# A change to a kernel

A Trainium2 kernel in raw Bass. Each change is traced through the code before it is run; then its result is given, and at the end why.

## The inputs

From the reference program:

~~~python
kernel_name = 'mk_gnn_preln_d2_gnn_r16_6123b6'
~~~

The reference program's inputs, by name, type and shape:

~~~text
x: float32 [3125, 256]
src: int32 [100000]
dst: int32 [100000]
edge_weight: float32 [100000]
L0_gnn_W1: float32 [256, 256]
L0_gnn_b1: float32 [256]
L0_gnn_g1: float32 [256]
L0_gnn_be1: float32 [256]
L0_gnn_W2: float32 [256, 256]
L0_gnn_b2: float32 [256]
L0_gnn_g2: float32 [256]
L0_gnn_be2: float32 [256]
L0_gnn_Wp: float32 [256, 256]
L0_gnn_bp: float32 [256]
L1_gnn_W1: float32 [256, 512]
L1_gnn_attn_l1: float32 [8, 64]
L1_gnn_attn_r1: float32 [8, 64]
L1_gnn_W2: float32 [512, 256]
L1_gnn_attn_l2: float32 [1, 256]
L1_gnn_attn_r2: float32 [1, 256]
~~~

## The kernel

This version passes the check below. Parts that the changes do not touch are left out, as marked.

~~~python
from contextlib import ExitStack
import concourse.bass as bass
from concourse import mybir
F32 = mybir.dt.float32
I32 = mybir.dt.int32
BF16 = mybir.dt.bfloat16
F8 = mybir.dt.float8e4
ALU = mybir.AluOpType
ACT = mybir.ActivationFunctionType
AX = mybir.AxisListType.X
P = 128
N = 3125
NB = 25
NP = NB * P
LAST = N - (NB - 1) * P
E = 100000
CH = 256
# ... lines 18 to 20 left out
JH = J // 2
EH = P * JH
NS = E // CH + NB
# ... lines 24 to 27 left out
BIG = 1.0e30
EPS = 1e-5
SPLIT = 13
# ... lines 31 to 36 stand in the diff
SB = 16
NSL = 13
SL0 = 8
# ... lines 40 to 56 left out
        self.sem, self.n, self.at = sem, 0, {}
    def inc(self, name=None):
        self.n += 1
        if name is not None:
            self.at[name] = self.n
        return self.sem, 1
    def last(self):
        return self.sem, self.n
# ... lines 65 to 74 left out
for b_ in ORDER:
    i_ = 0 if b_ == NB - 1 else b_ // 4
# ... lines 77 to 101 left out
for i_, g_ in enumerate(g_ for g_ in range(NG) if g_ not in OWN):
# ... lines 103 to 116 left out
for i_ in range(6):
    JOBS.setdefault(9 + 4 * i_, []).append(("fold", i_))
    JOBS.setdefault(49 + 4 * i_, []).append(("count", i_))
for i_ in range(3):
    JOBS.setdefault(33 + 4 * i_, []).append(("neg", i_))
for i_ in range(6):
    JOBS.setdefault(113 + i_, []).append(("turned", i_ // 3, i_ % 3))
for i_ in range(2):
# ... lines 125 to 131 left out
def program(nc, x, src, dst, ew, w1, b1, g1, be1, w2, b2, g2, be2, wp, bp,
            gw1, al1, ar1, gw2, al2, ar2, out):
    ctx = ExitStack()
    with ctx:
        def sb(name, shape, dt=F32):
            return ctx.enter_context(nc.sbuf_tensor(name, shape, dt))
        def sem(name):
            return ctx.enter_context(nc.semaphore(name))
# ... lines 140 to 156 left out
        a4 = sb("a4", [P, 2080])
        a5 = sb("a5", [P, 1792])
        src_n = sb("src_n", [P, J], I32)
        dst_n = sb("dst_n", [P, J], I32)
        mid = sb("mid", [P, 2 * J + 2048])
# ... lines 162 to 168 stand in the diff
        at_end = sb("at_end", [4, P], I32)
        wts = sb("wts", [P, 4384])
        w1s, w2s, wps = (wts[:, 512 * i:512 * (i + 1)].rearrange("p (k n) -> p k n", k=2) for i in range(3))
# ... lines 172 to 174 left out
        iota = sb("iota", [P, P])
# ... lines 176 to 183 left out
        pidx = sb("pidx", [P, 1])
        kidx = sb("kidx", [P, 1])
        small = sb("small", [P, 512])
# ... lines 187 to 193 stand in the diff
        mv = sb("mv", [P, NB, 2])
        rstd = sb("rstd", [P, NB])
        nmr = sb("nmr", [P, NB])
        nmu = sb("nmu", [P, NB])
        mhalf = sb("mhalf", [P, 1])
        mzero = sb("mzero", [P, 1])
        elr = sb("elr", [P, NB, 16])
        den = sb("den", [P, NB, 8])
        sidx = sb("sidx", [P, NB], I32)
# ... lines 203 to 207 left out
        bnd = sb("bnd", [1, 3], I32)
        bsrc = sb("bsrc", [P, NB])
        bcol = sb("bcol", [P, 8])
        bmax = sb("bmax", [8, 1])
        tbl = sb("tbl", [P, 3, 200], BF16)
        ps = ctx.enter_context(nc.psum_tensor("ps", [P, 8 * 512], F32))
# ... lines 214 to 219 stand in the diff
        def bc(ap, shape):
            return ap.to_broadcast(shape)
        def col(ap, w):
            return bc(ap.rearrange("p (k o) -> p k o", o=1), [P, ap.shape[1], w])
        def every(ap, n):
            return bc(ap.rearrange("p (o d) -> p o d", o=1), [P, n, ap.shape[1]])
# ... lines 226 to 229 left out
        hb = oh[:, :, :, :].rearrange("p a b c -> p a (b c)")
# ... lines 231 to 234 left out
        last = a3[0:1, 5500:5500 + 3 * P].bitcast(I32)
# ... lines 236 to 270 left out
        sti = a6[:, 1564:1564 + J].bitcast(I32)
        trb = [a4[:, o:o + 448].bitcast(BF16).rearrange("p (g e) -> p g e", e=P) for o in (0, 448)]
        rows2f = a6[:, 0:3072]
        rows2 = rows2f.bitcast(I32).rearrange("p (k u w) -> p k u w", k=4, u=2)
        rf2 = a4[:, 896:1920].rearrange("p (k w) -> p k w", k=4)
        ytw, ytf = a6[:, 0:256], a6[:, 256:512]
        temp = a1[:, 0:TB, :]
        obb = a1f[:, TB * D:TB * D + 2560].bitcast(BF16).rearrange("p (u n) -> p u n", u=2)
        obo = a1f[:, TB * D + 2560:TB * D + 3840].bitcast(F8).rearrange("p (u n) -> p u n", u=2)
# ... lines 280 to 285 stand in the diff
        etmp = a3[:, 0:4096].rearrange("p (u n) -> p u n", n=512)
        feat2 = a0[:, 0:NB * (D + 1)].rearrange("p (b w) -> p b w", w=D + 1)
        mpiece = [a0[:, 6425:6425 + PC], a0[:, 6425 + PC:6425 + 2 * PC], a3[:, 0:PC]]
        msmall = a4[:, 0:HX]
# ... lines 290 to 293 left out
        src2 = a1f[:, 2100:2100 + J].bitcast(I32)
# ... lines 295 to 308 left out
        def ysl(slot, K=2):
# ... lines 310 to 325 left out
        ot_in = {H: [sem(f"ot{H}_in{u}") for u in range(OT[H])] for H in (8, 1)}
        bnd_in, bsrc_in = sem("bnd_in"), sem("bsrc_in")
        gh_in = [sem(f"gh_in{r}") for r in range(NR)]
        ex_in = [sem(f"ex_in{q}") for q in range(8)]
        out_done = sem("out_done")
        consts = sem("consts")
# ... lines 332 to 337 left out
        hist_mm = sem("hist_mm")
        pe_turn, act_y = sem("pe_turn"), sem("act_y")
# ... lines 340 to 351 stand in the diff
        SCALED = {}
        for number_, steps_ in ((1, CONV1), (2, CONV2)):
            for t_ in sorted(steps_):
# ... lines 355 to 367 stand in the diff
                e.wait_ge(*V.last())
                e.tensor_copy(small[:, 32:32 + NB], smalli[:, 32:32 + NB]).then_inc(*V.inc())
                e.wait_ge(*V.last())
                e.tensor_tensor(small[:, 64:64 + NB], small[:, 32:32 + NB], ioc[:, 0:NB], ALU.add).then_inc(*V.inc())
                cmp = small[:, 128:128 + 24 * n].rearrange("p (k b) -> p k b", k=n)
                e.wait_ge(*V.last())
                e.tensor_tensor(cmp, col(sio[:, 0:n], 24), bc(small[:, 65:65 + 24].rearrange("p (o b) -> p o b", o=1), [P, n, 24]),
                                ALU.is_ge).then_inc(*V.inc())
                bs, cs, nbs = (small[:, o + 8 * i:o + 8 * i + n] for i in range(3))
# ... lines 377 to 379 left out
                e.tensor_scalar(nbs, bs, -128.0, None, ALU.mult).then_inc(*V.inc())
                e.tensor_tensor(cs, sio[:, 0:n], bs, ALU.subtract).then_inc(*V.inc())
                e.wait_ge(*V.last())
                e.tensor_scalar(cs, cs, float(top - 1), None, ALU.min).then_inc(*V.inc())
                e.wait_ge(*V.last())
                e.tensor_copy(smalli[:, ci:ci + n], cs).then_inc(*V.inc(name))
            def fold(g, at, k, i, n, c, H):
                e.wait_ge(*V.last())
                e.tensor_tensor(ftmp[:, 0:n], g[:, k, 0:n], at[:, i, :], ALU.mult).then_inc(*V.inc())
                e.wait_ge(*V.last())
                e.tensor_reduce(g[:, k, c:c + H], ftmp[:, 0:n].rearrange("p (h d) -> p h d", h=H), AX, ALU.add).then_inc(*V.inc())
# ... lines 391 to 444 left out
            e.tensor_copy(at_end[:, :], bank(4)[0:4, 2 * P:3 * P]).then_inc(*V.inc("regs"))
# ... lines 446 to 495 left out
            def job(name):
# ... lines 497 to 554 left out
                elif kind == "neg":
# ... lines 556 to 559 left out
                    elif name[1] == 1:
                        e.wait_ge(*V.last())
                        e.tensor_scalar(negh[:, :], negh[:, :], BIG, -BIG, ALU.mult, ALU.add).then_inc(*V.inc())
                        e.tensor_scalar(negt[:, :], negt[:, :], BIG, -BIG, ALU.mult, ALU.add).then_inc(*V.inc())
                    else:
# ... lines 565 to 567 left out
                        for c in (0, JH):
                            e.tensor_tensor_scan(firstm[:, c:c + JH], negh[:, c:c + JH], negh[:, c:c + JH], 0.0, ALU.add, ALU.min).then_inc(*V.inc())
                            e.tensor_tensor_scan(lastm[:, c:c + JH][:, ::-1], negt[:, c:c + JH][:, ::-1], negt[:, c:c + JH][:, ::-1], 0.0,
                                                 ALU.add, ALU.min).then_inc(*V.inc("row ends"))
                elif kind == "pas":
                    e.wait_ge(pe_prep, PREP["pas"])
                    e.tensor_copy(pas[:, :, :], mp[1][0:8, :].rearrange("p (w n) -> p w n", w=2)).then_inc(*V.inc("pas"))
                    e.memset(cte[:, 0:1], -BIG).then_inc(*V.inc("ends"))
                elif kind == "count":
                    if name[1] == 0:
                        e.wait_ge(*V.last())
                        e.memset(cnt, 0.0).then_inc(*V.inc())
                        e.tensor_scalar(small[:, 32:32 + NB], ioc[:, 0:NB], float(P), -0.5, ALU.mult, ALU.add).then_inc(*V.inc("thresholds"))
                    for b in (1 + 2 * name[1], 2 + 2 * name[1]):
                        e.wait_ge(*V.last())
                        e.tensor_scalar(junk1, dst_n[:, :], float(P * b), None, ALU.is_lt, ALU.add, accum_out=small[:, b:b + 1]).then_inc(*V.inc())
                elif kind == "counts":
                    e.wait_ge(counts_act, NB - SPLIT)
                    e.wait_ge(*V.last())
                    e.tensor_scalar(small[:, SPLIT:NB], small[:, 64 + SPLIT:64 + NB], float(J), 0.5, ALU.add, ALU.mult).then_inc(*V.inc("counts"))
                elif kind == "plan":
# ... lines 589 to 594 stand in the diff
                    if part == 0:
                        if w == 0:
                            e.wait_ge(src_in, 48)
# ... lines 598 to 601 left out
                        e.tensor_scalar(sti, src_n[:, :], (127, 7)[w], None, (ALU.bitwise_and, ALU.arith_shift_right)[w]).then_inc(*V.inc())
                        e.wait_ge(*V.last())
                        e.tensor_copy(o, sti).then_inc(*V.inc(("parts", w)))
                    else:
# ... lines 606 to 608 left out
                        for g in range(g0, g1_):
                            m = min(P, J - P * g)
                            e.tensor_copy(trb[w][0:m, g, :], mp[1][0:m, P * (g - g0):P * (g - g0 + 1)]).then_inc(*V.inc(name))
# ... lines 612 to 614 left out
                elif kind == "srci":
                    e.wait_ge(pe_prep, PREP[name])
                    e.tensor_copy(srci[:, name[1], :], mp[1][:, :]).then_inc(*V.inc(name))
                elif kind == "rf2 dst":
                    e.wait_ge(*V.last())
                    for i in range(4):
                        e.tensor_scalar(rf2[:, i, :].rearrange("p (u w) -> p u w", u=2), rows2[:, i, :, P:2 * P],
# ... lines 622 to 632 stand in the diff
                h = hb[:, o % 4, :]
                if name == "stats":
                    e.wait_ge(pe_product, NB * (number - 1) + o + 1)
# ... lines 636 to 640 left out
                elif name == "gelu":
                    e.wait_ge(scaled, SCALED[number, "stats", o])
                    e.scalar_tensor_tensor(out=h, in0=h, scalar=nmu[:, b:b + 1], in1=vec[:, ib + 1, :], op0=ALU.add, op1=ALU.mult).then_inc(*V.inc())
                    e.wait_ge(*V.last())
                    e.scalar_tensor_tensor(out=h, in0=h, scalar=rstd[:, b:b + 1], in1=vec[:, ib + 2, :],
                                           op0=ALU.mult, op1=ALU.add).then_inc(*V.inc(("h", number, o)))
# ... lines 647 to 723 left out
            def tables(H, el_sb, r):
# ... lines 725 to 734 left out
                e.wait_ge(*V.last())
                e.tensor_copy(tv[2], r).then_inc(*V.inc(("look", H)))
            def found(H, i, to):
# ... lines 738 to 744 stand in the diff
            def border():
                t = a0[:, 9800:10000].rearrange("p (h b) -> p h b", h=8)
                e.tensor_tensor(t, elr[:, :, 0:8].rearrange("p b h -> p h b"), bc(bsrc[:, :].rearrange("p (o b) -> p o b", o=1), [P, 8, NB]),
# ... lines 748 to 750 left out
            def er_sweeps(pause):
# ... lines 752 to 764 left out
                e.tensor_reduce(bmax[:, :], mp[0][0:8, 384:512], AX, ALU.max).then_inc(*V.inc())
                e.tensor_tensor_scan(cte[:, 1:2 * P + 1], pas[:, 0, :], mp[0][0:8, 0:2 * P], -BIG, ALU.add, ALU.max).then_inc(*V.inc("er ct"))
# ... lines 767 to 769 left out
                e.scalar_tensor_tensor(out=bmax[:, :], in0=bmax[:, :], scalar=0.2, in1=bmax[:, :], op0=ALU.mult, op1=ALU.max).then_inc(*V.inc())
# ... lines 771 to 782 left out
            def leaky(u, c0, c1):
# ... lines 784 to 829 left out
            def first_half():
# ... lines 831 to 844 left out
                for i in range(LOOKS_A):
                    g, q, m, _ = LOOKUPS[8][i]
# ... lines 847 to 849 left out
                    else:
                        for _ in steps:
                            pass
                        found(8, i, small[:, 400:432].rearrange("p (t h) -> p t h", h=8))
                        e.wait_ge(*V.last())
                        n = JH - j0
                        e.tensor_copy(elv[:, 8 * j0:8 * JH], small[:, 400:400 + 8 * n]).then_inc(*V.inc())
                        e.tensor_tensor(ers[1][:, 0:8 * (m - n)], ers[1][:, 0:8 * (m - n)], small[:, 400 + 8 * n:400 + 8 * m], ALU.add).then_inc(*V.inc())
# ... lines 858 to 860 left out
                        next(steps, None)
                for _ in leaky(0, 292, JH):
# ... lines 863 to 870 stand in the diff
                n = (i - LOOKS_A) % 4
                t = foundb[(i - LOOKS_A) // 4 % 2]
                found(8, i, t[:, 32 * n:32 * n + 8 * m].rearrange("p (t h) -> p t h", h=8))
                if n == 3 or i == len(LOOKUPS[8]) - 1:
                    to = 16 * g + q + m - JH
                    w = 32 * n + 8 * m
                    o = ers[1][:, 8 * to - w:8 * to]
                    e.wait_ge(*V.last())
                    e.tensor_tensor(o, o, t[:, 0:w], ALU.add).then_inc(*V.inc())
                    found_to[0] = to
# ... lines 881 to 892 left out
            def source_block(g):
                m = min(16, J - 16 * g)
                e.tensor_tensor(ohh2[SRC_AT[g]][:, 0:m, :], every(iotab[:, 0:NB], m), col(hib2[:, 16 * g:16 * g + m], NB), ALU.is_equal).then_inc(*V.inc())
            def attention2():
# ... lines 897 to 963 left out
                def output(i):
                    u = 4 * (i % 2)
                    b0, n, p = (4 * i, 4, P) if i >= 0 else (NB - 1, 1, SMALL)
                    acc = ps[0:p, 512 * u:512 * (u + n)].rearrange("p (j w) -> p j w", j=n)
# ... lines 968 to 972 left out
                    for j in range(n):
                        b = b0 + j
                        e.scalar_tensor_tensor(out=xres[0:p, b, :], in0=acc[:, j, 0:D], scalar=deg[0:p, b:b + 1], in1=xres[0:p, b, :],
                                               op0=ALU.mult, op1=ALU.add).then_inc(*V.inc(("out", i)))
# ... lines 977 to 993 left out
            first_half()
            for i in AFTER[-1]:
# ... lines 996 to 1013 stand in the diff
                    for i in range(n):
                        e.wait_ge(ex_in[(s + i) % 8], 16 * (s // 8 + 1))
                    e.tensor_copy(exps_ps[:, s % 8:s % 8 + n, :], exb[:, s % 8:s % 8 + n, :]).then_inc(head_ex, 1)
# ... lines 1017 to 1032 stand in the diff
            e.wait_ge(*V.last())
            for name, b in HEADS2:
                u = 2 * (b % 4)
# ... lines 1036 to 1043 left out
                if name == "elu":
                    e.tensor_tensor(blk, blk, col(den[:, b, :], 64), ALU.mult).then_inc(*V.inc())
# ... lines 1046 to 1056 left out
        LOOK = {8: (4, 256), 1: (16, 32)}
        LOOKUPS = {}
        for H, groups in GROUPS.items():
            LOOKUPS[H] = []
            for g in groups:
                jn = min(16, J - 16 * g)
                for q in range(0, jn, LOOK[H][0]):
                    LOOKUPS[H].append((g, q, min(LOOK[H][0], jn - q), q + LOOK[H][0] >= jn))
        LOOK0 = {8: 0, 1: len(LOOKUPS[8])}
        SEAT = {H: {g_: k_ for k_, g_ in enumerate(groups)} for H, groups in GROUPS.items()}
        LOOKS_A = sum(16 * g + q < JH for g, q, _, _ in LOOKUPS[8])
        ER_AT = 6
# ... lines 1069 to 1078 stand in the diff
            own = Steps(act_own)
            junk_a = yt[:, :, :].rearrange("p u n -> p (u n)")
            sgn = small[:, 208:208 + NSL]
            e.wait_ge(consts, NCONST)
            e.wait_ge(pe_prep, PREP["bcast chunks 2"])
            for k in range(1, NSL, 2):
                e.activation(junk_a[:, 0:N1], pbig[2][:, 0:N1], ACT.Sign, bias=sioh[:, k:k + 1], scale=-1.0, accum_out=sgn[:, k:k + 1]).then_inc(*own.inc())
                e.wait_ge(*own.last())
                e.activation(smalli[:, k:k + 1], sgn[:, k:k + 1], ACT.Copy, bias=N1 / 2, scale=0.5).then_inc(act_chunks, 1)
                e.activation(small[:, 128 + k:129 + k], sgn[:, k:k + 1], ACT.Copy, bias=N1 / 2, scale=0.5).then_inc(act_chunks, 1)
            e.wait_ge(x_in[0], 16)
            for b in range(NB):
                if b == 12:
                    e.wait_ge(x_in[1], 32)
                e.wait_ge(*own.last())
                e.activation(junk_a[:, 0:D], xres[:, b, :], ACT.Copy, accum_out=mv[:, b, 0:1]).then_inc(*own.inc())
            e.wait_ge(*own.last())
            e.activation(nmu[:, :], mv[:, :, 0], ACT.Copy, scale=-1.0 / D).then_inc(act_stat, 1)
            e.wait_ge(act_stat, 1)
            for b in range(NB):
                if b:
                    e.wait_ge(act_stat, b + 1)
                e.activation(junk_a[:, 0:D], xres[:, b, :], ACT.Square, bias=nmu[:, b:b + 1], accum_out=mv[:, b, 1:2]).then_inc(act_stat, 1)
# ... lines 1102 to 1111 left out
            ends = e.alloc_register("pair_end")
# ... lines 1113 to 1130 left out
            for number, steps in ((1, CONV1), (2, CONV2)):
                for t in range(max(steps) + 1):
# ... lines 1133 to 1145 left out
                    for name, o in steps[t]:
# ... lines 1147 to 1164 left out
                        elif name == "keep":
# ... lines 1166 to 1171 left out
                            e.activation(staged[:, u, :].rearrange("p (h w) -> p h w", w=65)[:, :, 0:64],
                                         bank(7).rearrange("p (h w) -> p h w", w=64), ACT.Copy).then_inc(act_keep, 1)
                    if number == 1:
                        for name in JOBS.get(t, ()):
                            if name[0] == "count":
                                if name[1] == 0:
                                    e.wait_ge(*V("thresholds"))
                                for b in (SPLIT + 2 * name[1], SPLIT + 2 * name[1] + 1):
                                    if b > SPLIT:
                                        e.wait_ge(counts_act, b - SPLIT)
                                    e.activation(junk_act, dst_n[:, :], ACT.Sign, bias=small[:, 32 + b:33 + b], scale=-1.0,
                                                 accum_out=small[:, 64 + b:65 + b]).then_inc(counts_act, 1)
            def exps(u):
                hf = JH * 4
# ... lines 1186 to 1205 stand in the diff
                    u = 2 * (b % 4)
                    e.wait_ge(*V("elu", b))
# ... lines 1208 to 1212 left out
                elif name == "keep":
                    pb = bank(PB3[b % 4])
                    e.wait_ge(pe_heads2, b + 1)
                    e.activation(feat2[:, b, 0:D], pb[:, 0:D], ACT.Copy).then_inc(act_heads2, 1)
                    e.activation(elr[:, b, 0:2], pb[:, D:D + 2], ACT.Copy).then_inc(act_heads2, 1)
            def node_row(k):
                w = min(512, NP - 512 * k)
                e.wait_ge(rows2_mm, 2 * NTH2[k] - 1)
                e.activation(rows_d[0][:, 512 * k:512 * k + w], bank(4 * (k % 2))[:, 0:w], ACT.Copy).then_inc(act_rows, 1)
            node_row(6)
            for t, (i, hi) in enumerate(TILES2):
# ... lines 1224 to 1227 left out
                e.activation(c, c, ACT.Exp, bias=els[:, 1, hi:hi + 1]).then_inc(act_coef, 1)
        def tensor(e):
# ... lines 1230 to 1269 left out
            for s in range(S):
# ... lines 1271 to 1290 left out
                e.matmul(ps[:, bass.ds(c, W2)].rearrange("p (k d) -> p k d", k=2), lo, mvr[:, b % RB, g, 2:4, :, z], start=False, stop=True,
                         skip_group_check=True)
                e.matmul(ps[:, bass.ds(c, WC)], lo, mvr[:, b % RB, g, 0, :, z], start=False, stop=True, skip_group_check=True)
                e.matmul(ps[:, bass.ds(c, WC)], lo, mvr[:, b % RB, g, 1, :, z], start=False, stop=True,
                         skip_group_check=True).then_inc(slot_done, 1)
# ... lines 1296 to 1299 left out
            def dense(number, t):
# ... lines 1301 to 1314 left out
                acc = [bank(2 * (i % 2) + f) for f in range(2)]
# ... lines 1316 to 1319 left out
                for f in range(2):
                    m = e.matmul(acc[f].rearrange("p (x d) -> p x d", x=8), X[:, hi, P * f:P * (f + 1)], a, start=(hi == 0), stop=end,
                                 skip_group_check=True)
# ... lines 1323 to 1419 left out
            e.matmul(mp[0][:, 0:NB], ones[:, :], deg[:, :], start=True, stop=True).then_inc(pe_prep, 1)
            e.matmul(mp[0][:, 32:32 + NB], upper[:, :], deg[:, :], start=True, stop=True).then_inc(pe_prep, 1)
# ... lines 1422 to 1429 left out
            def look(H, i):
                W = H * NB
                per, stride = LOOK[H]
                g, q, m, _ = LOOKUPS[H][i]
# ... lines 1434 to 1440 stand in the diff
                    e.wait_ge(*V("look", H))
# ... lines 1442 to 1448 stand in the diff
                        e.matmul(pp[:, k, 0:W], ot[0:100, 16 * P + P * c:16 * P + P * (c + 1)], nbf[0:100, (q + k) % 4, :], start=True, stop=False)
                    for z in range(3):
                        t = e.matmul(pp[:, k, 0:W], ot[:, (q + k) * P:(q + k + 1) * P], tbl[:, z, 0:W], start=(H == 1 and z == 0), stop=(z == 2))
                t.then_inc(pe_look, 1)
            def carry(u):
                e.wait_ge(V.sem, V.at["max col", u])
                for w in range(2):
                    t = e.transpose(mp[0][0:8, P * w:P * (w + 1)], heads(fvs)[:, 0 if w else JH - 1, :], ident[:, :])
# ... lines 1457 to 1463 left out
            def first_half():
                for i in range(LOOKS_A):
                    look(8, i)
                    if i == MARK["er col"] + 2:
# ... lines 1468 to 1470 left out
                        e.transpose(mp[0][0:8, 384:512], bcol[:, :], ident[:, :]).then_inc(pe_carry, 1)
# ... lines 1472 to 1482 left out
            def attention2():
# ... lines 1484 to 1501 left out
                for t, (i, hi) in enumerate(TILES2):
# ... lines 1503 to 1510 left out
                    for j in range(4 if i >= 0 else 1):
                        p = P if i >= 0 else SMALL
# ... lines 1513 to 1528 stand in the diff
                if s == MARK["max col", 1]:
# ... lines 1530 to 1536 stand in the diff
                    e.wait_ge(act_y, TURN[3, name, b] - 1)
                    turn(3, name, b, etmp[:, 2 * (b % 4), :], 4, tp[b % 2])
                elif name == "product":
# ... lines 1540 to 1545 left out
        def gpsimd(e):
            own = Steps(pool_own)
            e.iota(iota[:, :], [[1, P]], base=0, channel_multiplier=0, allow_small_or_imprecise_dtypes=True).then_inc(consts, 1)
            e.iota(iotab[:, :], [[1, P]], base=0, channel_multiplier=0, allow_small_or_imprecise_dtypes=True).then_inc(consts, 1)
# ... lines 1550 to 1566 stand in the diff
            e.memset(ends[:, 1:2], 5000).then_inc(consts, 1)
            e.tensor_scalar(sioh[:, :], sio[:, :], 0.5, None, ALU.add).then_inc(consts, 1)
            e.wait_ge(tab_in, 64)
            for k in range(NSL):
                e.wait_ge(*((act_chunks, k + 1) if k % 2 else V("slot chunks", k)))
                e.indirect_dma_start(out=srows[:, k, :], out_offset=None, in_=tab_d,
                                     in_offset=bass.IndirectOffsetOnAxis(ap=smalli[:, k:k + 1], axis=0)).then_inc(srows_in[k >= SL0], 16)
            def scale(b, mark, n=1):
                r, m, q = (t[:, b:b + n] for t in (rstd, nmu, nmr))
                e.wait_ge(*mark)
                e.tensor_scalar(r, mv[:, b:b + n, 1], EPS, None, ALU.add).then_inc(*own.inc())
                e.tensor_scalar(m, mv[:, b:b + n, 0], -1.0, None, ALU.mult).then_inc(*own.inc())
                e.wait_ge(*own.last())
                e.tensor_tensor(r, r, bc(mhalf[:, :], [P, n]), ALU.pow).then_inc(*own.inc())
                e.wait_ge(*own.last())
                e.tensor_tensor(q, m, r, ALU.mult).then_inc(scaled, 1)
            for b in range(0, NB, GRP):
                r, m, q = (t[:, b:b + GRP] for t in (rstd, nmu, nmr))
                e.wait_ge(act_stat, b + GRP + 1)
                e.tensor_scalar(r, mv[:, b:b + GRP, 1], 1.0 / D, EPS, ALU.mult, ALU.add).then_inc(*own.inc())
                e.wait_ge(*own.last())
                e.tensor_tensor(r, r, bc(mhalf[:, :], [P, GRP]), ALU.pow).then_inc(*own.inc())
                e.wait_ge(*own.last())
                e.tensor_tensor(q, m, r, ALU.mult).then_inc(scaled, 1)
            for t in range(max(CONV1) + 1):
# ... lines 1592 to 1594 left out
                for name in JOBS.get(t, ()):
                    if name == "gather rows2":
                        e.wait_ge(*V("plan2"))
                        e.wait_ge(*V("turned", 1, 2))
                        for k in range(4):
                            e.indirect_dma_start(out=rows2f[:, 768 * k:768 * (k + 1)].bitcast(I32), out_offset=None,
                                                 in_=tab_d.rearrange("(c u) w -> c (u w)", u=2),
                                                 in_offset=bass.IndirectOffsetOnAxis(ap=smalli[:, 67 + k:68 + k], axis=0)).then_inc(rows2_in, 16)
# ... lines 1603 to 1614 left out
            e.wait_ge(*V("look", 8))
            for u in range(4):
                e.wait_ge(st_out[u], 16 * len(range(u, NB, 4)))
            def gather_heads(s):
                r = s % NR
                if s >= NR:
                    e.wait_ge(head_mm, s - NR + 1)
                for k in range(2):
                    e.indirect_dma_start(out=hrows[2 * r + k], out_offset=None, in_=t2,
                                         in_offset=bass.IndirectOffsetOnAxis(ap=srci[:, k, s:s + 1], axis=0)).then_inc(gh_in[r], 16)
# ... lines 1625 to 1633 stand in the diff
            e.wait_ge(*V("mxn clear"))
            for k in ROWS2:
                for b in blocks_of(k):
                    e.indirect_dma_start(out=mxn[:, b:b + 1], out_offset=None, in_=mx_d, in_offset=bass.IndirectOffsetOnAxis(ap=sidx[:, b:b + 1], axis=0),
                                         bounds_check=EP - 1, oob_is_err=False).then_inc(mxn_in[k], 16)
        def sync(e):
            chunk_regs = [e.alloc_register(f"sc{i}") for i in range(4)]
# ... lines 1641 to 1747 left out
            for t in range(max(CONV2) + 2):
# ... lines 1749 to 1760 left out
                for name, o in CONV2.get(t - 1, ()):
# ... lines 1762 to 1768 left out
            AHEAD = max(k for k, i in enumerate(LAST_OF[8]) if i <= AFTER[-1][-1]) + OT[8]
            slot_of = {i: s for s, l in AFTER.items() for i in l}
# ... lines 1771 to 1777 stand in the diff
                for i, (xx, y) in enumerate(((0, hf), (hf, JH * 8))):
                    e.wait_ge(act_exp, 2 * u + i + 1)
                    e.dma_start(exd[:, xx:y], fvs[:, xx:y]).then_inc(exs_out, 16)
            e.wait_ge(*V("look", 8))
# ... lines 1782 to 1785 left out
            for g in range(3, LOOKS_A // 4 + 3):
# ... lines 1787 to 1791 left out
            for s in range(NS):
                q = s % 8
                if s >= 8 and s % 4 == 0:
                    e.wait_ge(head_ex, s // 4 - 1)
                if s % 4 == 0:
                    e.load(chunk_regs, cr[s // P:s // P + 1, s % P:s % P + 4])
                for g in later.get(s, ()):
                    one_hots_back(8, g)
                if s == written:
# ... lines 1801 to 1803 left out
                c = e.snap(chunk_regs[s % 4], min_val=0, max_val=NC - 1)
                e.dma_start(exb[:, q, :], ex_d[bass.ds(c, 1), :, :].rearrange("o p f -> (o p) f")).then_inc(ex_in[q], 16)
# ... lines 1806 to 1811 stand in the diff
                if q >= NPC:
                    e.wait_ge(*V("coefficient", NB * (i + 1) + 5 * k + 4 - 5 * NPC))
                e.dma_start(mpiece[q % NPC].rearrange("p (x n) -> p x n", x=8),
                            mt_d[8 * i:8 * (i + 1), :, 320 * k:320 * (k + 1)].rearrange("x p n -> p x n")).then_inc(mpiece_in[q % NPC], 16)
            e.wait_ge(head_mm, NS)
            for g in range(3):
                one_hots_back(1, g)
            e.wait_ge(*V("look", 1))
# ... lines 1820 to 1865 left out
~~~

## The check

Each version is built for the chip and then run in the instruction-level simulator with its race detector on. The run must end, and the outputs must be finite and agree with the reference within bounds. A version can fail by a data race, a semaphore race, a deadlock, NaN or inf, wrong values, a read of memory that it has not written, or a refusal by the build. The simulator fills memory that was never written with NaN and refuses most reads of bytes that still belong to an earlier tile.

## Change 1, to the kernel above

~~~diff
--- before.py
+++ after.py
@@ -31,6 +31,9 @@
 GRP = 5
 NR = 10
 W1 = 520
+RO = 10
+S0 = 178
+RUNS = 2 * NB
 OT = {8: 3, 1: 4}
 WIN = 4
 S = 1568
@@ -162,7 +165,11 @@
         negh, negt = mid[:, 0:J], mid[:, J:2 * J]
         ndl = mid[:, 2 * J:2 * J + 1024].rearrange("p (u n) -> p u n", u=2)
         srci = mid[:, 2 * J + 1024:].bitcast(I32).rearrange("p (u n) -> p u n", u=2)
-        br = sb("br", [4, P], I32)
+        acc_at = sb("acc_at", [4, P], I32)
+        acc_lim = sb("acc_lim", [4, P], I32)
+        run_endf = sb("run_endf", [1, 64])
+        run_end = sb("run_end", [1, 64], I32)
+        slot_no = sb("slot_no", [4, P])
         cr = sb("cr", [4, P], I32)
         at_tab = sb("at_tab", [NSL, P], I32)
         at_free = sb("at_free", [NSL, 16], I32)
@@ -187,7 +194,6 @@
         smalli = sb("smalli", [P, 80], I32)
         ends = sb("ends", [1, 2], I32)
         oh = sb("oh", [P, 4, 2, P])
-        oht = sb("oht", [P, 2, P])
         exb = sb("exb", [P, 8, 16])
         yt = sb("yt", [P, 2, 512])
         stat = sb("stat", [P, NB, 6])
@@ -214,6 +220,8 @@
         def bank(i):
             return ps[:, 512 * i:512 * (i + 1)]
         pbig = [ps[:, 1024 * i:1024 * (i + 1)] for i in range(3)]
+        def run_sum(r):
+            return pbig[(r + 1) % 2].rearrange("p (u w) -> p u w", u=2)[:, :, 0:W1 // 2]
         tp = [bank(4), bank(5)]
         mp = [bank(6), bank(7)]
         banks = tp + mp
@@ -280,6 +288,8 @@
         staged = a4[:, 0:2080].rearrange("p (u n) -> p u n", n=520)
         hpair = [a3[:, 2 * W1 * i:2 * W1 * (i + 1)] for i in range(6)] + [wts[:, 2 * W1 * i:2 * W1 * (i + 1)] for i in range(4)]
         hrows = [t[:, W1 * k:W1 * (k + 1)] for t in hpair for k in range(2)]
+        run_no = small[0:4, 128:256]
+        ohs = [oh[:, i, :, :] for i in range(4)] + [a4[:, 544 + 256 * i:800 + 256 * i].rearrange("p (k n) -> p k n", k=2) for i in range(RO - 4)]
         foundb = [t.rearrange("p b w -> p (b w)")[:, 0:128] for t in (stat[:, :, :], den[:, :, :])]
         acc1 = a0[:, :]
         a13 = acc1.rearrange("p (b h w) -> p b h w", h=8, w=65)
@@ -340,12 +350,13 @@
         pe_product, pe_project, pe_features, pe_heads2 = (sem(n) for n in ("pe_product", "pe_project", "pe_features", "pe_heads2"))
         act_gelu, act_norm, act_keep, act_exp = (sem(n) for n in ("act_gelu", "act_norm", "act_keep", "act_exp"))
         pe_look, pe_carry = sem("pe_look"), sem("pe_carry")
-        head_oh, head_mm, head_add, head_mul, head_ex = (sem(n) for n in ("head_oh", "head_mm", "head_add", "head_mul", "head_ex"))
+        head_oh, head_mm, head_mul, head_ex = (sem(n) for n in ("head_oh", "head_mm", "head_mul", "head_ex"))
+        acc_ready, acc_out = sem("acc_ready"), sem("acc_out")
         act_elu, act_heads2 = sem("act_elu"), sem("act_heads2")
-        pool_clear, pool_own = sem("pool_clear"), sem("pool_own")
+        pool_own = sem("pool_own")
         act_own = sem("act_own")
         V = Steps(sem("vector_step"))
-        NCONST = 17
+        NCONST = 18
         NACC = [3 if i == 0 else 2 for i in range(DG)]
         def acc_count(number, i):
             return (number - 1) * sum(NACC) + sum(NACC[:i])
@@ -355,13 +366,7 @@
                 for name_, o_ in steps_[t_]:
                     if name_ in ("stats", "residual"):
                         SCALED[number_, name_, o_] = NB // GRP + len(SCALED) + 1
-        def block_of(e, regs, s, table):
-            if s % 4 == 0:
-                k = s // P
-                e.load(regs, table[k:k + 1, s % P:s % P + 4])
-            return e.snap(regs[s % 4], min_val=0, max_val=NB - 1)
         def vector(e):
-            regs = [e.alloc_register(f"vb{i}") for i in range(4)]
             def plan(sh, n, top, o, ci, name):
                 e.wait_ge(*V.last())
                 e.tensor_scalar(smalli[:, 32:32 + NB], smalli[:, 0:NB], sh, None, ALU.arith_shift_right).then_inc(*V.inc())
@@ -589,6 +594,12 @@
                     e.wait_ge(pe_prep, PREP["counts"])
                     e.tensor_copy(smalli[:, 0:NB], mp[1][:, 0:NB]).then_inc(*V.inc("counted"))
                     plan(8, 4, NC, 336, 67, "plan2")
+                    e.tensor_scalar(run_endf[:, 0:NB - 1], small[0:1, 65:64 + NB], float(S0), None, ALU.min).then_inc(*V.inc())
+                    e.tensor_copy(run_endf[:, NB:2 * NB - 1], small[0:1, 65:64 + NB]).then_inc(*V.inc())
+                    e.memset(run_endf[:, NB - 1:NB], float(S0)).then_inc(*V.inc())
+                    e.memset(run_endf[:, 2 * NB - 1:64], float(NS)).then_inc(*V.inc())
+                    e.wait_ge(*V.last())
+                    e.tensor_copy(run_end[:, :], run_endf[:, :]).then_inc(*V.inc("run ends"))
                 elif kind == "turned":
                     w, part = name[1:]
                     o = (slo, shi)[w]
@@ -622,11 +633,17 @@
                                         small[:, 352 + i:353 + i], None, ALU.add).then_inc(*V.inc("rf2 dst"))
                 elif kind == "ndl":
                     e.wait_ge(pe_prep, PREP[name])
-                    e.tensor_scalar(ndl[:, name[1], :], mp[1][:, :], -1.0, None, ALU.mult).then_inc(*V.inc(name))
+                    e.tensor_copy(ndl[:, name[1], :], mp[1][:, :]).then_inc(*V.inc(name))
                 elif kind == "slots2":
                     e.wait_ge(pe_prep, PREP["slots2"])
-                    e.tensor_copy(br[:, :], mp[1][0:4, 0:P]).then_inc(*V.inc())
+                    e.tensor_scalar(run_no[:, :], slot_no[:, :], float(S0), float(NB), ALU.is_ge, ALU.mult).then_inc(*V.inc())
+                    e.wait_ge(*V.last())
+                    e.scalar_tensor_tensor(out=run_no[:, :], in0=run_no[:, :], scalar=1.0, in1=mp[1][0:4, 0:P], op0=ALU.add, op1=ALU.add).then_inc(*V.inc())
                     e.tensor_copy(cr[:, :], mp[1][0:4, P:2 * P]).then_inc(*V.inc("slots2"))
+                    e.wait_ge(*V.last())
+                    e.tensor_copy(acc_lim[:, :], run_no[:, :]).then_inc(*V.inc())
+                    e.wait_ge(*V.last())
+                    e.tensor_scalar(acc_at[:, :], acc_lim[:, :], 1, 10, ALU.bitwise_and, ALU.arith_shift_left).then_inc(*V.inc("run table"))
             def conv(number, name, o):
                 ib = 3 * (number - 1)
                 b = ORDER[o]
@@ -738,7 +755,7 @@
                 W = H * NB
                 per, stride = LOOK[H]
                 g, q, m, _ = LOOKUPS[H][i]
-                pp = pbig[i % 3 if H == 1 else RING["look", i][0]][:, 0:per * stride].rearrange("p (t w) -> p t w", w=stride)
+                pp = pbig[i % 3 if H == 1 else RING[i][0]][:, 0:per * stride].rearrange("p (t w) -> p t w", w=stride)
                 e.wait_ge(pe_look, LOOK0[H] + i + 1)
                 e.tensor_reduce(to, pp[:, 0:m, 0:W].rearrange("p t (h d) -> p t h d", d=NB), AX, ALU.max).then_inc(*V.inc(("found", H, i)))
             heads = lambda t: t.rearrange("p (j h) -> p j h", h=8)
@@ -863,8 +880,6 @@
                     pass
                 for _ in largest(0, lambda: ()):
                     pass
-                e.wait_ge(*V.last())
-                e.memset(acc1[:, 0:3136], 0.0).then_inc(*V.inc("acc clear"))
             found_to = [0]
             def found_b(i):
                 g, q, m, _ = LOOKUPS[8][i]
@@ -996,18 +1011,12 @@
                 found_b(i)
             steps = second_half()
             e.wait_ge(*V.last())
-            e.wait_ge(pool_clear, 2)
-            def add_heads(s):
-                e.wait_ge(head_mm, s + 1)
-                if s:
-                    e.wait_ge(head_add, s)
-                else:
-                    e.wait_ge(*V("acc clear"))
-                b = block_of(e, regs, s, br)
-                d = acc1[:, bass.ds(b * W1, W1)].rearrange("p (u w) -> p u w", u=2)
-                e.tensor_tensor(d, d, pbig[RING["slot", s][0]].rearrange("p (u w) -> p u w", u=2)[:, :, 0:260], ALU.add).then_inc(head_add, 1)
             for s in range(NS):
-                r = s % NR
+                r, so = s % NR, s % RO
+                if s >= RO:
+                    e.wait_ge(head_mm, s - RO + 1)
+                for k in range(2):
+                    e.tensor_scalar(ohs[so][:, k, :], iota[:, :], ndl[:, k, s:s + 1], None, ALU.is_equal).then_inc(head_oh, 1)
                 e.wait_ge(gh_in[r], 32 * (s // NR + 1))
                 if s % 4 == 0:
                     n = min(4, NS - s)
@@ -1017,16 +1026,12 @@
                     e.wait_ge(head_ex, s // 4 + 1)
                 bv = hpair[r].rearrange("p (h d) -> p h d", h=16)
                 e.tensor_tensor(bv, bv, col(exps_ps[:, s % 8, :], 65), ALU.mult).then_inc(head_mul, 1)
-                if s >= 2:
-                    add_heads(s - 2)
-                    for i in AFTER.get(s - 2, ()):
-                        found_b(i)
+                for i in AFTER.get(s - LOOK_LAG, ()) if s >= LOOK_LAG else ():
+                    found_b(i)
                 SLOT[0] = s
                 for _ in range(2 if s < max(AFTER) else 4):
                     next(steps, None)
-            add_heads(NS - 2)
-            add_heads(NS - 1)
-            e.wait_ge(head_add, NS)
+            e.wait_ge(acc_out, RUNS)
             e.tensor_scalar(den[:, :, :], a13[:, :, :, 64], 1e-30, None, ALU.max).then_inc(*V.inc())
             e.wait_ge(*V.last())
             e.reciprocal(den[:, :, :], den[:, :, :]).then_inc(*V.inc())
@@ -1069,10 +1074,12 @@
         AFTER = {}
         for i_ in range(LOOKS_A, len(LOOKUPS[8])):
             AFTER.setdefault(-1 if i_ < LOOKS_A + 9 else int((i_ - LOOKS_A - 9) * 1.85), []).append(i_)
-        uses = [("look", i_) for i_ in range(LOOKS_A)] + [("look", i_) for i_ in AFTER[-1]]
-        for s_ in range(NS):
-            uses += [("slot", s_)] + [("look", i_) for i_ in AFTER.get(s_, ())]
-        RING = {use: (n_ % 3, uses[n_ - 3] if n_ >= 3 else None) for n_, use in enumerate(uses)}
+        LOOK_LAG = 3
+        RING = {}
+        for i_ in range(len(LOOKUPS[8])):
+            u_ = i_ % 3 if i_ < LOOKS_A + len(AFTER[-1]) else 2
+            before_ = [k_ for k_ in range(i_) if RING[k_][0] == u_]
+            RING[i_] = (u_, before_[-1] if before_ else None)
         MARK, SLOT = {}, [-1]
         PEC = {name_: n_ + 1 for n_, name_ in enumerate(["er", "er in", ("max", 0), ("max in", 0), ("max", 1), ("max in", 1), "max2", "max2 in"])}
         def scalar(e):
@@ -1186,20 +1193,29 @@
                 for i, (xx, y) in enumerate(((0, hf), (hf, JH * 8))):
                     e.wait_ge(*V("less max", u, i))
                     e.activation(fvs[:, xx:y], fvs[:, xx:y], ACT.Exp).then_inc(act_exp, 1)
+            def prepare(r):
+                phase, b = divmod(r, NB)
+                i = acc1[:, W1 * b:W1 * (b + 1)].rearrange("p (u w) -> p u w", u=2) if phase else bc(mzero[:, :].rearrange("p (a b) -> p a b", a=1), [P, 2, W1 // 2])
+                e.activation(run_sum(r), i, ACT.Copy).then_inc(acc_ready, 1)
             exps(0)
-            for s in range(NS):
-                so = s % 4
-                for k in range(2):
-                    if s >= 4:
-                        e.wait_ge(head_mm, s - 3)
-                    elif s == 0 and k == 0:
-                        e.wait_ge(*V("slots2"))
-                    if s or k:
-                        e.wait_ge(head_oh, 2 * s + k)
-                    e.activation(oht[:, k, :], iota[:, :], ACT.Abs, bias=ndl[:, k, s:s + 1]).then_inc(*own.inc())
-                    e.wait_ge(*own.last())
-                    e.activation(oh[:, so, k, :], oht[:, k, :], ACT.Relu, bias=1.0, scale=-1.0).then_inc(head_oh, 1)
-                if s == MARK["less max", 1] + 4:
+            e.wait_ge(*V("run ends"))
+            for i in AFTER[-1][-3:]:
+                e.wait_ge(*V("found", 8, i))
+            prepare(0)
+            prepare(1)
+            run_regs = [e.alloc_register(f"run_end{i}") for i in range(4)]
+            run_at = e.alloc_register("run_at")
+            for r in range(RUNS):
+                if r % 4 == 0:
+                    e.load(run_regs, run_end[0:1, r:r + 4])
+                e.reg_alu(run_at, run_regs[r % 4], 1, ALU.max)
+                e.wait_ge(head_mm, run_at)
+                b = r % NB
+                e.activation(acc1[:, W1 * b:W1 * (b + 1)].rearrange("p (u w) -> p u w", u=2), run_sum(r), ACT.Copy).then_inc(acc_out, 1)
+                if r + 2 < RUNS:
+                    e.wait_ge(acc_out, r + 1)
+                    prepare(r + 2)
+                if r == NB - 1:
                     exps(1)
             for name, b in HEADS2:
                 if name == "elu":
@@ -1434,7 +1450,7 @@
                 k = SEAT[H][g]
                 u = k % OT[H]
                 nbf = small[:, 0:2 * W].bitcast(BF16).rearrange("p (t w) -> p t w", t=4)
-                b, before = (i % 3, ("look", i - 3) if i >= 3 else None) if H == 1 else RING["look", i]
+                b, before = (i % 3, i - 3 if i >= 3 else None) if H == 1 else RING[i]
                 pp = pbig[b][:, 0:per * stride].rearrange("p (t w) -> p t w", w=stride)
                 ot = ots[H][u]
                 if i == 0:
@@ -1442,7 +1458,7 @@
                 if q == 0:
                     e.wait_ge(ot_in[H][u], 16 * (k // OT[H] + 1))
                 if before is not None:
-                    e.wait_ge(*(V("found", H, before[1]) if before[0] == "look" else (head_add, before[1] + 1)))
+                    e.wait_ge(*V("found", H, before))
                 for k in range(m):
                     c = (q + k) // 4
                     if H == 8:
@@ -1513,16 +1529,28 @@
                         m = e.matmul(bank(u + j)[0:p, 0:D + 1], coef[t % R2][:, P * j:P * j + p], feat2[:, hi, :], start=(hi == 0), stop=(hi == NB - 1))
                     m.then_inc(coef_mm, 1)
             first_half()
+            e.wait_ge(*V("run table"))
+            col_regs = []
+            lim_regs = [e.alloc_register(f"acc_lim{n}") for n in range(4)]
+            lim = e.alloc_register("acc_lim")
             for s in range(NS):
-                r, so = s % NR, s % 4
-                b, before = RING["slot", s]
+                r, so = s % NR, s % RO
+                k0, w0 = divmod(s, P)
+                if s % 4 == 0:
+                    for g in col_regs:
+                        e.free_register(g)
+                    col_regs = [e.alloc_register(f"acc_at{s}_{n}") for n in range(4)]
+                    e.load(col_regs, acc_at[k0:k0 + 1, w0:w0 + 4])
+                    e.load(lim_regs, acc_lim[k0:k0 + 1, w0:w0 + 4])
+                e.reg_alu(lim, lim_regs[s % 4], 1, ALU.max)
+                e.wait_ge(acc_ready, lim)
                 e.wait_ge(head_oh, 2 * s + 2)
                 e.wait_ge(head_mul, s + 1)
-                e.wait_ge(*(V("found", 8, before[1]) if before[0] == "look" else (head_add, before[1] + 1)))
+                c = e.snap(col_regs[s % 4], donate=True, min_val=0, max_val=1024)
                 for u in range(2):
                     for k in range(2):
-                        t = e.matmul(pbig[b][:, 512 * u:512 * u + 260], oh[:, so, k, :], hrows[2 * r + k][:, 260 * u:260 * (u + 1)],
-                                     start=(k == 0), stop=(k == 1))
+                        t = e.matmul(ps[:, 512 * u:512 * u + 2048][:, bass.ds(c, 260)], ohs[so][:, k, :], hrows[2 * r + k][:, 260 * u:260 * (u + 1)],
+                                     start=False, stop=True, skip_group_check=True)
                 t.then_inc(head_mm, 1)
                 for i in AFTER.get(s, ()):
                     look(8, i)
@@ -1530,7 +1558,7 @@
                     carry(1)
                 if s == MARK["max ct", 1]:
                     carry_in(1)
-            e.wait_ge(head_add, NS)
+            e.wait_ge(acc_out, RUNS)
             for name, b in HEADS2:
                 if name == "turn":
                     e.wait_ge(*V("elu2", b))
@@ -1550,17 +1578,18 @@
             e.iota(ioc[:, :], [[1, 32]], base=0, channel_multiplier=0, allow_small_or_imprecise_dtypes=True).then_inc(consts, 1)
             e.iota(sio[:, :], [[P, NSL]], base=0, channel_multiplier=1, allow_small_or_imprecise_dtypes=True).then_inc(consts, 1)
             e.iota(wio[:, :], [[2 * P, 4]], base=2, channel_multiplier=2, allow_small_or_imprecise_dtypes=True).then_inc(consts, 1)
+            e.iota(slot_no[:, :], [[1, P]], base=0, channel_multiplier=P, allow_small_or_imprecise_dtypes=True).then_inc(consts, 1)
             e.iota(count1, [[1, N1]], base=1, channel_multiplier=0, allow_small_or_imprecise_dtypes=True).then_inc(consts, 1)
             e.iota(pidx[:, :], [[1, 1]], base=0, channel_multiplier=1, allow_small_or_imprecise_dtypes=True).then_inc(consts, 1)
             e.memset(mhalf[:, :], -0.5).then_inc(consts, 1)
             e.memset(mzero[:, :], 0.0).then_inc(consts, 1)
             e.memset(ident[:, :], 0.0).then_inc(consts, 1)
-            e.wait_ge(consts, 10)
+            e.wait_ge(consts, 11)
             e.affine_select(out=ident[:, :], in_=ident[:, :], compare_op=ALU.not_equal, fill=1.0, base=0,
                             pattern=[[-1, P]], channel_multiplier=1).then_inc(consts, 1)
             e.memset(ones[:, :], 1.0).then_inc(consts, 1)
             e.memset(upper[:, :], 0.0).then_inc(consts, 1)
-            e.wait_ge(consts, 13)
+            e.wait_ge(consts, 14)
             e.affine_select(out=upper[:, :], in_=upper[:, :], compare_op=ALU.is_ge, fill=1.0, base=0,
                             pattern=[[-1, P]], channel_multiplier=1).then_inc(consts, 1)
             e.memset(ends[:, 0:1], -1).then_inc(consts, 1)
@@ -1625,9 +1654,6 @@
             e.wait_ge(*V("cin", 0))
             for s in range(NR):
                 gather_heads(s)
-            e.memset(acc1[:, 3136:6400], 0.0).then_inc(pool_clear, 1)
-            e.wait_ge(*V("leaky", 0))
-            e.memset(acc1[:, 6400:], 0.0).then_inc(pool_clear, 1)
             for s in range(NR, NS):
                 gather_heads(s)
             e.wait_ge(mx_out, 16)
@@ -1771,7 +1797,7 @@
             later = {}
             for g in range(AHEAD + 1, len(LAST_OF[8])):
                 later.setdefault(slot_of[LAST_OF[8][g - OT[8]]] + 10, []).append(g)
-            written = min(MARK["less max", 1] + 12, 192)
+            written = S0 + 8
             def numerators(u):
                 exd = ex_d.rearrange("c p f -> (c p f)")[EH * 8 * u:EH * 8 * (u + 1)].rearrange("(p n) -> p n", p=P)
                 hf = JH * 4
@@ -1806,6 +1832,7 @@
             natural(src2, src, src2_in)
             for u in range(4):
                 e.wait_ge(st_out[u], 16 * len(range(u, NB, 4)))
+            e.wait_ge(head_mm, NS)
             e.dma_start(msmall, mt_d[NHEX - 1, :, :]).then_inc(msmall_in, 16)
             def mpiece_load(q):
                 i, k = divmod(q, 5)
~~~

### Trace

1. The diff in order.
 - Constants RO=10, S0=178, RUNS=50 are added.
 - `br` becomes `acc_at`, `acc_lim`, `run_endf`, `run_end`, `slot_no`; `oht` goes.
 - `run_sum(r)` is a view of pbig[(r+1)%2], banks 0-3.
 - `run_no` is small[0:4,128:256]; `ohs` is 4 seats in `oh` plus 6 in a4[:,544:2080].
 - Semaphores `head_add` and `pool_clear` go; `acc_ready` and `acc_out` come; NCONST is 18.
 - Vector: `block_of` goes, plan2 makes `run_end`, ndl changes sign, slots2 makes the tables, and the acc clear goes.
 - The Vector slot loop makes the one-hots and no longer adds; looks lag by 3.
 - RING holds only looks; late looks sit in pbig[2].
 - Scalar: `prepare`, evacuation by register waits, and exps(1) at r=24.
 - Tensor: matmuls at a register offset with start=False.
 - Pool: one iota is added, two memsets go. Sync: `written` is 186, and msmall waits on head_mm.

2. Space: removed 512 + 1024 = 1536 bytes per partition, added 512 + 512 + 256 + 256 + 512 = 2048. The growth is 512 bytes; the total cannot be formed. The last ohs seat ends at 544 + 6·256 = 2080, exactly the width of a4.

3. Constants: is the Pool numbering right? The new iota precedes both waits, which go 10→11 and 13→14, and NCONST goes 17→18. The counts agree.

4. Run ends. NS = 100000//256 + 25 = 415. `plan` leaves slot starts in small[64+b], so small[65:89] holds the ends of blocks 0..23. run_endf[0:24] takes min(end,178), index 24 is 178, indices 25..48 take the ends, 49..63 are 415. All of 0..63 are written before the int copy, which waits V.last(). Loads at r=0,4,..,48 read at most index 51. Every read cell has a writer.

5. Slot table. run_no = (slot ≥ 178)·25 + 1 + block, so it is r+1. acc_lim = r+1, acc_at = ((r+1)&1)·1024, matching pbig[(r+1)%2]. Slot 0: r=0, column 1024, limit 1. Slot 178 in about block 10: r=35, limit 36, column 0; run_sum(35) is pbig[0]. Slot 414: r=49, limit 50. The mp[1] reads precede the "slots2" increment on the same queue, so PE's reuse stays guarded. `small[0:4,128:256]` was already scratch for the plan's `cmp` (128:224); later readers are in lines left out, and none printed reads it after slots2.

6. Written bits: does start=False add onto the Scalar engine's data? The Trainium skill's PSUM page states that Scalar writes neither set nor clear the bits, and a matmul overwrites where a bit is clear. The looks with start=True leave columns of banks 0-3 partly clear. Run 0 (pbig[1]) and run 1 (pbig[0]) are prepared from `mzero`, so overwriting and adding give the same result in either case. Blocks 0 and 1 have slots in phase 0, so all 260 columns of all four banks are set afterwards. Does a later start=True clear them? Later looks have u_=2, banks 4-5; carries use mp. Phase-1 seeds of acc1 are therefore added to. The nonzero seed survives here.

7. First prepare against the looks: RING gives i%3 through AFTER[-1], nine looks, and Scalar waits "found" for the last three, one per pbig. All earlier reads of banks 0-3 are finished by then.

8. Bank conflicts. Scalar evacuates run r after head_mm ≥ its end; PE then may write run r+1, in the other pair. prepare(r+2) follows acc_out ≥ r+1, and PE waits acc_ready ≥ r+3. For an empty run (r=11..24) evac(11) reads prepare(11) with no PE in between: acc_out ≥ 11 was waited in iteration 10, and evac(10) came after prepare(11) on a queue that the Trainium skill calls strict FIFO, so that wait covers it. Runs 48 and 49 are nonempty and go through PE's acc_ready and head_mm. prepare(25), in iteration 23, reads acc1 block 0 after acc_out ≥ 24.

9. acc1 without its clear: phase 0 runs 0..24 write all 25·520 = 13000 columns, empty runs writing their zeros, before phase 1 reads them. Were the removed waits ("leaky", "cin") guarding a0? Scalar writes only after exps(0), the found waits and head_mm, and Vector starts the slot loop after first_half and its steps; that order holds.

10. One-hots. Vector writes ohs[s%10] after head_mm ≥ s−9; PE waits head_oh ≥ 2s+2. ndl is now positive and `is_equal` against iota gives the same matrix. The a4 seats start at s=4, after gh_in of slot 0, whose gather followed the Pool's st_out waits, so staged's DMA reads are over. msmall, in a4 from column 0, now waits head_mm ≥ 415.

11. Late looks: can PE and Vector block each other? Look i after slot s needs found(i−1), done in Vector trip (s−1 or s−2)+3, at most s+2. Trip s+2 needs head_mm ≥ s−7 and gathers needing the same. PE has done slot s. With J about 782 there are about 98 late looks, the last after slot about 162, found at 165 < 415.

12. The phase change. Sync stops at s=186 for act_exp of half 1. Scalar reaches exps(1) at r=24 after head_mm ≥ 178. PE stops at slot 178 until prepare(35). Vector can reach trip 183, since 184..187 need exb 186. So "less max",1 must be traced by slot 183 and PE's carries at MARK slots by 177. From about slot 162 four steps run per trip, 16 trips to 177, 64 steps. The step count lies in lines left out, so MARK values cannot be read. The old `min(MARK+12, 192)` does not settle it. Chunk c = s − b is below 186 at the stop, whereas half 1 starts near chunk 195, so no early load needs the missing numerators. No printed line closes a cycle.

13. Operands and registers: bc(mzero) to [P,2,260], Scalar Copy PSUM→SBUF, integer and/shift on int32, ds(c,260) with c ≤ 1024 inside 2048 columns; all fit. The moving width is 260 ≤ 512 in one bank. `snap(donate=True)` with `free_register` every four slots has no printed line against it.

14. End: Vector and PE wait acc_out ≥ 50, exactly the evacuations; PE's reuse of banks 0-3 follows. `den` as foundb is free, the last found being about slot 165.

15. Weighing: the riskiest access is the start=False matmul onto Scalar-written sums; it is closed by runs 0 and 1 being seeded with zero and by late looks moving to pbig[2]. The residual risk is the position of the unseen MARK slots against S0=178. The forecast is a pass.

Verdict before the run: it passes the check (chance of passing: 75 in 100).

### Result

The version passed the check. It also gave the right result on a Trainium2 chip.

## Why change 1 passed

A near version deadlocked:

~~~text
DeadlockException: Deadlock detected!
simulate(): machine quiescent with 50 timeline(s) still parked — deadlock:
  core 0 I-2504: parked on SemWait { wait: SyncWait { sync_type: semaphore, id: 202, ant_name: Some("pe_look"), wait_mode: sem_ge_imm, wait_value: Some(102), wait_reg: None }, receive_overhead_ns: 7 }
  core 0 I-26663: parked on SemWait { wait: SyncWait { sync_type: semaphore, id: 214, ant_name: Some("vector_step"), wait_mode: sem_ge_imm, wait_value: Some(1338), wait_reg: None }, receive_overhead_ns: 29 }
[cut]
~~~

From that version to this one:

~~~diff
--- before.py
+++ after.py
@@ -1027,5 +1027,5 @@
                 bv = hpair[r].rearrange("p (h d) -> p h d", h=16)
                 e.tensor_tensor(bv, bv, col(exps_ps[:, s % 8, :], 65), ALU.mult).then_inc(head_mul, 1)
-                for i in AFTER.get(s - LOOK_LAG, ()):
+                for i in AFTER.get(s - LOOK_LAG, ()) if s >= LOOK_LAG else ():
                     found_b(i)
                 SLOT[0] = s
~~~

The place easiest to break is the `-1` key of `AFTER`. It holds the looks issued before slot 0, and Vector's slot loop now asks for `AFTER.get(s - LOOK_LAG, ())`. With `LOOK_LAG = 3`, trip s=2 would ask for key -1. The guard `if s >= LOOK_LAG else ()` stops that.

In the near version trip 2 calls `found_b` again for those looks. `inc` does `self.at[name] = self.n`, so each name such as ("found", 8, i) moves to its second, later count. PE then waits on that count: `e.wait_ge(*V("found", 8, before))`.

The message fits. `pe_look` 102 is look i=101. With J=782 (ceil of 100000/128; its definition is not printed), LOOKS_A is 98, so 101 is the fourth of the nine early looks, and its RING predecessor is 98. Vector is likely parked before its loop in the first `found_b(101)`. PE is likely parked in look 101, waiting for `vector_step` 1338, the re-recorded found of 98, which only trip 2 gives. The message names neither engine, and its list is cut.

The rule comes from the code and the message: a repeated step name moves every wait on it that is traced after the repeat. In this version each found is issued once, so looks 98 to 106 wait only on earlier steps.

The trace in hindsight. The forecast was right. Step 11 came closest: its lag arithmetic (found by trip s+2) holds, but it never tried s=2, where the lag reaches key -1, so the riskiest spot was left unexamined.

False: step 11, "about 98 late looks": 98 is all looks past LOOKS_A; nine precede slot 0, leaving 89 after slots. Step 9, "the removed waits ("leaky", "cin")": the cin wait stays, as context before `gather_heads`. Step 5, "none printed reads it after slots2": `look` reads `nbf`, which for H=8 is `small[:, 0:400]` and covers columns 128 to 255; the lines that refill it are left out. Step 8, "an empty run (r=11..24)": with slot 178 in block 10, runs 25 to 34 are empty too, and the same waits cover them. Step 11, "needs found(i−1)": not for the first late look, 107, whose `RING` predecessor is 104.

Steps 5, 9 and 12 lean on left-out lines: other users of small, readers of a0, and the MARK slots and chunk numbering. The pass settles for these inputs that exps(1) at r=24 does not block. The start=False accumulation of step 6 also gave the right result on the chip.

To carry over. When a loop body is delayed by a lag and indexes a table that has a sentinel key such as -1, run the first trips by hand. A replayed step that re-records its name moves every wait on that name that is traced after the replay.
